# A change to a kernel

A Trainium2 kernel in raw Bass. Each change is traced through the code before it is run; then its result is given, and at the end why.

## The inputs

From the reference program:

~~~python
kernel_name = 'mk_adaln_d1_jaxref_r4_dd7f69'
_drawn_inputs = setup_inputs
def setup_inputs(seed: int=0):
    np.random.seed(seed)
    _w = jnp.asarray
    def _L0_attn_setup():
        import jax, jax.numpy as jnp
        import numpy as np
        BH = 32
        BW = 32
        key = jax.random.key(seed)
        k1, k2, k3, k4 = jax.random.split(key, 4)
        B, S, K, N = (2, 512, 1024, 1024)
        data = jax.random.normal(k1, (B, S, K), dtype=jnp.float32)
        weight = jax.random.normal(k2, (N, K), dtype=jnp.float32) * 0.02
        bias = jax.random.normal(k3, (N,), dtype=jnp.float32) * 0.02
        Nb, Kb = (N // BH, K // BW)
        block_on = jax.random.uniform(k4, (Nb, Kb)) < 0.3
        mask = jnp.repeat(jnp.repeat(block_on, BH, axis=0), BW, axis=1).astype(jnp.int32)
        return {'data': data, 'mask': mask, 'weight': weight, 'bias': bias}
    _L0_attn_in = _L0_attn_setup()
    def _L0_ffn_setup():
        import jax, jax.numpy as jnp
        import numpy as np
        D_MODEL = 1024
        D_FF = 2752
        def _dequant_matmul(x, w_int, s):
            w = w_int.astype(jnp.float32) * s
            return x @ w.T
        key = jax.random.key(seed)
        ks = jax.random.split(key, 7)
        x = jax.random.normal(ks[0], (4, 512, D_MODEL), dtype=jnp.float32)
        gate_w = jax.random.randint(ks[1], (D_FF, D_MODEL), -128, 128, dtype=jnp.int32)
        up_w = jax.random.randint(ks[2], (D_FF, D_MODEL), -128, 128, dtype=jnp.int32)
        down_w = jax.random.randint(ks[3], (D_MODEL, D_FF), -128, 128, dtype=jnp.int32)
        gate_s = jax.random.uniform(ks[4], (D_FF, 1), dtype=jnp.float32) * 0.01
        up_s = jax.random.uniform(ks[5], (D_FF, 1), dtype=jnp.float32) * 0.01
        down_s = jax.random.uniform(ks[6], (D_MODEL, 1), dtype=jnp.float32) * 0.01
        return {'x': x, 'gate_w': gate_w, 'gate_s': gate_s, 'up_w': up_w, 'up_s': up_s, 'down_w': down_w, 'down_s': down_s}
    _L0_ffn_in = _L0_ffn_setup()
    _L0_c = _w((lambda *s: np.random.randn(*s).astype(np.float32) * 0.05)(1, 1024))
    _L0_wmod = _w((lambda *s: np.random.randn(*s).astype(np.float32) * 0.05)(1024, 6 * 1024) * 1024 ** (-0.5))
    _d = {'L0_attn_data': _L0_attn_in['data'], 'L0_attn_mask': _L0_attn_in['mask'], 'L0_attn_weight': _L0_attn_in['weight'], 'L0_attn_bias': _L0_attn_in['bias'], 'L0_ffn_gate_w': _L0_ffn_in['gate_w'], 'L0_ffn_gate_s': _L0_ffn_in['gate_s'], 'L0_ffn_up_w': _L0_ffn_in['up_w'], 'L0_ffn_up_s': _L0_ffn_in['up_s'], 'L0_ffn_down_w': _L0_ffn_in['down_w'], 'L0_ffn_down_s': _L0_ffn_in['down_s'], 'L0_c': _L0_c, 'L0_wmod': _L0_wmod}
    _x0 = _d['L0_attn_data']
    _d['L0_attn_data'] = jax.random.normal(jax.random.fold_in(jax.random.key(seed), 1), (1, 2048, 1024), dtype=_x0.dtype)
    del _x0
    return _d
def setup_inputs(seed=0):
    import zlib
    import numpy as np
    out = dict(_drawn_inputs(seed))
    spreads = {}
    factors = {'L0_attn_bias': 7.937}
    for name, (base, spread) in spreads.items():
        noise = np.random.default_rng([zlib.crc32(name.encode()), seed]).standard_normal(out[name].shape)
        drawn = base * np.exp(spread * noise) if base else spread * noise
        out[name] = jnp.asarray(drawn.astype(out[name].dtype))
    for name, factor in factors.items():
        out[name] = (out[name] * factor).astype(out[name].dtype)
    return out
~~~

## The kernel

This version passes the check below. Parts that the changes do not touch are left out, as marked.

~~~python
from contextlib import ExitStack
import concourse.bass as bass
from concourse import mybir
F32 = mybir.dt.float32
F16 = mybir.dt.float16
I32 = mybir.dt.int32
ALU = mybir.AluOpType
ACT = mybir.ActivationFunctionType
AXX = mybir.AxisListType.X
P = 128
EPS = 1e-5
GATE_FLOOR = 0.25
def adaln_kernel(nc, data, mask, weight, bias, gate_w, gate_s, up_w, up_s, down_w, down_s, c_in, wmod, out):
    T, D = data.shape[1], data.shape[2]
# ... lines 15 to 17 left out
    KT = D // P
    KA = D // A
    NT = T // P
    H = 512
    FT = F // P
# ... lines 23 to 25 left out
    NB = D // Q
    FC = 3
# ... lines 28 to 34 stand in the diff
    NC = 7
    HE = NC * 2 * H
# ... lines 37 to 51 left out
    mod_v = wmod.rearrange("(p t) n -> p t n", p=P)
    with ExitStack() as ctx:
        ctx.enter_context(nc.allow_non_contiguous_dma(reason="the scales of the weights, once, 22 KB"))
        def sem(name):
            return ctx.enter_context(nc.semaphore(name))
        small = ctx.enter_context(nc.sbuf_tensor("small", [P, SMALL], F32))
        ident = ctx.enter_context(nc.sbuf_tensor("ident", [P, P], F32))[:, :]
        WORK = nc.sbuf_bytes_remaining // 64 * 64
        work = ctx.enter_context(nc.sbuf_tensor("work", [P, WORK // 4], F32))
        def at(o, nbytes, dt=F32):
            assert o % 4 == 0 and nbytes % 4 == 0 and o + nbytes <= WORK, (o, nbytes, WORK)
            v = work[:, o // 4:(o + nbytes) // 4]
            return v if dt == F32 else v.bitcast(dt)
# ... lines 65 to 68 left out
        O_WC = O_BC0 + NJ * 2 * HE
        O_STG = O_WC + 3 * SLOT_B
        O_TRN = O_STG + 2 * 4 * D
        O_GBS = O_TRN + 4 * D
# ... lines 73 to 83 left out
        gbs = at(O_GBS, 4 * D)
# ... lines 85 to 104 left out
        tb = at(o, 4 * D)
# ... lines 106 to 115 left out
        wc = [at(ow, SLOT_B, F16).rearrange("p (m c f) -> p m c f", m=NC, c=NJ)
              for ow in (O_WC, O_WC + SLOT_B, O_WC + 2 * SLOT_B, O_X1)]
# ... lines 118 to 120 left out
        h2o = [[at(O_GA + 4 * H * (2 * k + half), 4 * H, F16).rearrange("p (j s t) -> p s j t", j=NJ, s=2)
                for half in range(2)] for k in range(2)]
# ... lines 123 to 128 stand in the diff
        QL = 2 * NT - 1
        HQ = H // 2
        h2i = [at(oh, HB, F16).rearrange("p (c t) -> p c t", t=P) for oh in (2 * (FT + 1) * D, O_X, O_X + HB)]
        assert 2 * (FT + 1) * D + HB <= O_WC
        io = [at(O_X + 2 * HB + 4 * H * k, 4 * H) for k in range(4)]
        tmp = at(O_X + 2 * HB + 4 * 4 * H, 4 * H)
        PIECE = KT * H
        unit16 = [at(4 * PIECE * k, 4 * PIECE) for k in range(5)]
        late = at(O_X + 4 * KT * D + 2 * 4 * D, 4 * PIECE)
        mid = at(O_Z1 + 4 * D, 4 * PIECE)
        o = 5 * 4 * PIECE
        msum = at(o, 4 * NB * KT)
        o += 4 * NB * KT
# ... lines 142 to 148 stand in the diff
        assert 4 * D <= 2 * D + 4 * H and 4 * P <= 2 * H
        acc = [acc_a, gbs, acc_a, hf[0], acc_a, gbs]
# ... lines 151 to 156 left out
        def cols(n):
            used[0] += n
            assert used[0] <= SMALL
            return small[:, used[0] - n:used[0]]
        NF = FT + 1
        cvec = cols(KT)
        csil = cols(KT)
        colm = cols(4 * KT)
        sgs = cols(NF)
        sus = cols(NF)
        mag = cols(NF)
        bnst = [cols(12) for _ in range(2)]
        mv = [[cols(2)] * 6, [cols(2) for _ in range(6)]]
        ve = [cols(1) for _ in range(2)]
        rstd = [[cols(1)] * 6, [cols(1) for _ in range(6)]]
        mhalf = cols(1)
        eps = cols(1)
        one = cols(1)
        two = cols(1)
# ... lines 176 to 190 stand in the diff
        tail_bank = [bank[6], bank[7]]
        down_bank = [(bank[6], bank[7]), (bank[0], bank[1]), (bank[2], bank[3]), (bank[4], bank[5])]
        consts_set = sem("consts_set")
        c_loaded = sem("c_loaded")
        silu_c_done = sem("silu_c_done")
# ... lines 196 to 208 stand in the diff
        mask_total = sem("mask_total")
        mask_bits = sem("mask_bits")
        w_masked = [sem(f"w_masked{r}") for r in range(KT)]
        w_turned = sem("w_turned")
        wT_ready = sem("wT_ready")
# ... lines 214 to 217 left out
        bounds_in = sem("bounds_in")
        bounds_out = sem("bounds_out")
# ... lines 220 to 267 left out
        scaled = sem("scaled")
        res_ready = sem("res_ready")
# ... lines 270 to 276 stand in the diff
        GROUPS += [(c, b) for c in range(SK, FT - SK) for b in range(2)]
        GROUPS += [(c, b) for b in range(2) for c in range(FT - SK, FT)]
        NG = len(GROUPS)
        TAIL_BEFORE = {GROUPS.index((FT - SK, 1)): 0, NG - 1: 1}
# ... lines 281 to 284 left out
        UNITS = [("gu", c, g) for c in range(SK) for g in range(2)]
        NDN = FC * (D // P) + 1
        turned_in = {}
        FREE = {4: 4, 5: 5, 6: 6}
        for k in range(NG):
            turned_in[k] = []
            for u in range(2 * SK, 2 * FT + 1):
                if k == (FREE[u // 2] if u // 2 in FREE else u - 6):
                    turned_in[k].append(len(UNITS))
                    UNITS.append(("gu", u // 2, u % 2) if u < 2 * FT else ("tail", FT, 0))
            v = k - 7
            if 0 <= v < NDN:
                turned_in[k].append(len(UNITS))
                UNITS.append(("dn", v // FC, v % FC) if v < NDN - 1 else ("dnl", 0, 0))
        NUNIT = len(UNITS)
        assert NUNIT == 2 * FT + 1 + NDN
        UNIT_INC = 16 * A
        def unit_count(u):
            n = 0
# ... lines 304 to 308 left out
        dn_index = {u: n for n, u in enumerate(w for w in range(NUNIT) if UNITS[w][0] in ("dn", "dnl"))}
        TAIL_UNIT = [k[0] for k in UNITS].index("tail")
        MID = {3: 0, 6: 1, 7: 3, 8: 5, 9: 6, **{t: t - 2 for t in range(10, NT + 1)}}
        END = {6: 2, 7: 4, 9: 7}
        SUMS_AT = {6: 1, 7: 3, 8: 5, 10: 7, **{t: t - 2 for t in range(11, LAST + 1, 2)}}
# ... lines 314 to 323 left out
        def tb_of(r):
            return tb_late if r in (2, 3) else tb
        def wait_summed(eng, m):
            n = SUMMED.index(m) + 1
            eng.wait_ge(dve_summed, n + sum(1 for k in SUMMED[:n] if 6 <= k < 10))
        def mask_rows(eng, r):
            w = wst[r].rearrange("p (b i) -> p b i", i=Q)
            bits = msum[:, NB * r:NB * (r + 1)].rearrange("p (b o) -> p b o", o=1).to_broadcast([P, NB, Q])
            eng.tensor_tensor(w, w, bits, ALU.mult).then_inc(w_masked[r], 1)
# ... lines 333 to 339 left out
        def _(sp):
            def load_x(t):
                sp.dma_start(xt[par(t)], x_v[t]).then_inc(x_loaded[par(t)], 16)
            def load_piece(m):
                if m in (4, 6):
                    sp.wait_ge(row_summed, m // 2 - 1)
                elif m in (5, 7):
# ... lines 347 to 356 stand in the diff
                kind, c, g = UNITS[u]
# ... lines 358 to 360 left out
                for a in range(A):
# ... lines 362 to 364 left out
                    elif kind == "tail":
# ... lines 366 to 368 left out
                    elif kind == "dn":
# ... lines 370 to 376 left out
            load_piece(0)
            load_piece(1)
            load_x(1)
            load_piece(2)
            load_piece(3)
            for g in range(2):
                for r in range(4 * g, 4 * g + 4):
                    sp.dma_start(mst[r], m_v[r]).then_inc(m_loaded[r], 16)
                for r in TURNS[4 * g:4 * g + 4]:
                    sp.dma_start(wst[r], w_v[r]).then_inc(w_loaded[r], 16)
                if g == 0:
                    load_piece(4)
                    load_piece(5)
# ... lines 390 to 393 left out
            load_piece(6)
            load_piece(7)
            sp.wait_ge(w_turned, 2 * KT)
            sp.dma_start(gab, bias.rearrange("(o n) -> o n", o=1).to_broadcast([P, D])).then_inc(bias_loaded, 16)
            load_piece(8)
            load_piece(9)
# ... lines 400 to 404 left out
            for t in range(1, NT + 1):
                if t <= LAST - 3:
# ... lines 407 to 416 stand in the diff
                load_unit(u)
# ... lines 418 to 421 left out
            sp.wait_ge(lo_ready, NT)
# ... lines 423 to 428 stand in the diff
            sp.wait_ge(down_stored, 16 * NDN)
# ... lines 430 to 436 left out
            last_of_blk = [GROUPS.index((FT - 1, b)) for b in range(2)]
# ... lines 438 to 478 left out
        def _(pool):
            pool.memset(small[:, :], 0.0).then_inc(consts_set, 1)
            pool.memset(ident, 0.0).then_inc(consts_set, 1)
# ... lines 482 to 499 left out
            def rstd_of(L, n):
                pool.wait_ge(mv_done[L], n + 1)
                pool.tensor_tensor(ve[L], mv[L][place(n)][:, 1:2], eps, ALU.add).then_inc(ve_done[L], 1)
                pool.wait_ge(ve_done[L], n + 1)
                pool.tensor_tensor(rstd[L][place(n)], ve[L], mhalf, ALU.pow).then_inc(rstd_done[L], 1)
            def add_bias(t):
                pool.wait_ge(x_loaded[par(t)], 16 * (t // 2) + 16)
                pool.tensor_tensor(xg[par(t)], xt[par(t)], gab, ALU.add).then_inc(xg_ready, 1)
# ... lines 508 to 534 left out
            def pair_sums(c):
                w = wc[c % NWC]
                pool.wait_ge(unit_cast, UNITS.index(("gu", c, 1)) + 1)
                pool.tensor_tensor(w[:, S1], w[:, S3], w[:, A22], ALU.add).then_inc(pool_sum, 1)
                pool.wait_ge(pool_sum, 3 * c + 1)
                pool.tensor_tensor(w[:, S2], w[:, S1], w[:, A11], ALU.subtract).then_inc(pool_sum, 1)
                pool.tensor_tensor(w[:, S3], w[:, A11], w[:, S3], ALU.subtract).then_inc(pool_sum, 1)
# ... lines 542 to 553 stand in the diff
                    pool.dma_start(bc_d[(t - 12) // 2], stage.rearrange("p m s e -> p (m s e)")).then_inc(stage_stored, 16)
                if t == 0:
                    pool.wait_ge(ga_ready, 1)
                    pool.wait_ge(x_copied, 2)
                    for i in range(2):
                        pool.tensor_tensor(xg[i], xg[i], gab, ALU.add).then_inc(xg_ready, 1)
                if t in SUMS_AT:
                    sums(SUMS_AT[t])
                if t <= LAST:
                    rstd_of(1, t)
                if t <= LAST:
                    pool.wait_ge(x1_ready, t + 1)
                if t <= LAST - 2:
# ... lines 567 to 576 stand in the diff
                pool.wait_ge((lo1_ready, lo2_ready)[half], g + 1)
# ... lines 578 to 593 left out
            for g in range(NG + 1):
# ... lines 595 to 597 left out
                if g:
                    store_h2(g - 1, 0)
                    for u in turned_in[g - 1]:
                        if u in dn_index:
                            store_down(u)
                    store_h2(g - 1, 1)
                if g == 1:
                    sums(LAST)
# ... lines 606 to 610 left out
        def _(act):
            act.wait_ge(consts_set, NCONST)
            act.wait_ge(c_loaded, 16)
            act.activation(csil, cvec, ACT.Silu).then_inc(silu_c_done, 1)
            for v in range(2):
                act.wait_ge(row_summed, v + 1)
                act.activation(acc[v][:, 0:H], rowsum[v], ACT.Copy).then_inc(row_copied, 1)
            act.wait_ge(acc_used, 2)
            act.activation(colm[:, 0:KT], colp[:, 0:KT], ACT.Copy).then_inc(cols1_ready, 1)
            act.activation(colm[:, KT:2 * KT], colp[:, KT:2 * KT], ACT.Copy, bias=1.0).then_inc(cols1_ready, 1)
            act.wait_ge(cols1_ready, 2)
            def shift_scale(dst, src, L):
                for c in range(KT):
                    last = act.activation(dst[:, c, :], src[:, c, :], ACT.Identity,
                                          scale=colm[:, (2 * L + 1) * KT + c:(2 * L + 1) * KT + c + 1],
                                          bias=colm[:, 2 * L * KT + c:2 * L * KT + c + 1])
                return last
# ... lines 628 to 634 left out
            def evacuate(t):
                act.wait_ge(attn_done, t + 1)
                act.activation(x1[t], pA[:, 2 * t:2 * t + 2, :].rearrange("p h n -> p (h n)"), ACT.Copy)\
# ... lines 638 to 640 left out
            for n in range(2 * KT):
# ... lines 642 to 648 stand in the diff
                    act.wait_ge(lo_ready, 2)
                elif r >= 6:
                    act.wait_ge(lo_ready, r if r % 2 == 0 else r - 1)
                shift_scale(hf_of(r)[par(r)].rearrange("p (c t) -> p c t", c=KT), z2T_c, 1).then_inc(hf_ready, 1)
# ... lines 653 to 660 stand in the diff
                if r % 2 == 0:
                    act.wait_ge(hf_ready, r + 1)
                    if r in (10, 12):
                        act.wait_ge(stage_stored, 16 * (r - 8) // 2)
                    if r == 14:
                        act.wait_ge(attn_done, NT)
                    act.activation(dst[:, B11:B21 + 1, 0], hf0.rearrange("p (m e) -> p m e", m=2), ACT.Copy)\
                       .then_inc(hi_ready, 1)
                else:
                    act.wait_ge(sums_ready, 4 * (r // 2) + 4)
                    act.activation(dst[:, T1:B22 + 1, 0], hf1.rearrange("p (m e) -> p m e", m=2), ACT.Copy)
                    act.activation(dst[:, T3:T2 + 1, 0], tb_of(r).rearrange("p (m e) -> p m e", m=2), ACT.Copy)
                    act.activation(dst[:, T4, 0], hf0[:, H:2 * H], ACT.Copy).then_inc(hi_ready, 1)
            def cast_unit(u):
# ... lines 675 to 682 stand in the diff
                        act.wait_ge(z_done[1], NT)
# ... lines 684 to 686 left out
                    act.activation(dst.rearrange("p m c f -> p (m c f)"), trn_of(u), ACT.Copy).then_inc(unit_cast, 1)
                elif kind == "tail":
                    act.wait_ge(p3_done, last_group_of(c - NWC) + 1)
                    act.activation(wc[c % NWC][:, 0:2].rearrange("p m c f -> p (m c f)"), trn_of(u), ACT.Copy)\
                       .then_inc(unit_cast, 1)
                else:
                    if dn_index[u]:
                        act.wait_ge(down_stored, 16 * dn_index[u])
                    if kind == "dn":
                        act.activation(dcast[:, 0:CF * P], trn_of(u)[:, 0:CF * P], ACT.Copy).then_inc(unit_cast, 1)
                    else:
                        act.activation(dcast[0:FL, :], trn_of(u)[0:FL, :], ACT.Copy)
                        act.activation(dcast[FL:P, :], trn_of(u)[FL:P, :], ACT.Copy, scale=1.0 / LO).then_inc(unit_cast, 1)
# ... lines 700 to 702 left out
            for t in range(2, NT + 1):
                if 11 <= t <= LAST and t != 13:
                    hi_part(t - 3)
                if t <= LAST - 1:
                    turn_out(t + 1)
                if t == 13:
                    hi_part(t - 3)
# ... lines 710 to 734 left out
            def hi_of(g, half):
# ... lines 736 to 738 left out
                act.activation(h2o[g % 2][half][:, 0], up[half].rearrange("p (j t) -> p j t", j=NJ), ACT.Copy,
# ... lines 740 to 745 left out
            def tail_of(blk, half):
# ... lines 747 to 755 left out
                act.activation(tail_out[lo_h], ps[up_h], ACT.Copy, scale=1.0 / LO)
                act.activation(tail_out[up_h], ps[up_h], ACT.Copy, scale=1.0 / LO).then_inc(tail_hi_ready, 1)
            act.wait_ge(z_done[0], NT)
            act.wait_ge(xg_ready, NT)
            for g in range(NG + 1):
# ... lines 761 to 764 left out
                if g < NG:
                    act.wait_ge(p1_done, g + 1)
                    if g:
                        act.wait_ge(gate1_ready, g)
# ... lines 769 to 776 stand in the diff
                        if u in dn_index:
                            cast_unit(u)
                    silu_of(g - 1, 1)
                if g < NG:
                    act.wait_ge(p6_done, g + 1)
                    if g:
# ... lines 783 to 788 stand in the diff
                    second_input(LAST)
                if g < NG:
# ... lines 791 to 795 left out
                    if g == 0:
                        second_input(LAST - 1)
                        hi_part(LAST - 1)
                    for u in turned_in[g]:
                        if u not in dn_index:
                            cast_unit(u)
            for q in range(QL):
# ... lines 803 to 805 left out
                act.activation(tmp, down_bank[q % 4][0], ACT.Copy).then_inc(tmp_ready, 1)
        @block.tensor
        def _(pe):
            def transpose(L, t):
                z, dst, taken = ((z1, z1T, hT1_ready), (z2, z2T, hf_ready))[L]
                zc = z.rearrange("p (c k) -> p c k", c=KT)
                pe.wait_ge(z_done[L], t + 1)
                if t >= 1:
                    pe.wait_ge(taken, t)
                for c in range(KT):
                    last = pe.transpose(dst[:, c // 4, (c % 4) * P:(c % 4 + 1) * P], zc[:, c], ident)
                last.then_inc(t_done[L], 1)
            def attend(t, h, ks=range(KT)):
                if h == 0:
                    pe.wait_ge(hT1_ready, t + 1)
                    if t in (2, 3):
                        pe.wait_ge(evacuated, t - 1)
                    elif t >= 4:
                        pe.wait_ge(pair_free, t - 3)
                for c in ks:
                    last = pe.matmul(pA[:, 2 * par(t) + h, :], hT1[par(t)][:, c, :], wT[:, c, h * H:(h + 1) * H],
                                     start=(c == 0), stop=(c == KT - 1))
                if h == 1 and c == KT - 1:
                    last.then_inc(attn_done, 1)
            def columns(v, dst):
# ... lines 831 to 836 left out
                for c in range(KT):
                    rhs = share if v < 2 and c < KT // 2 else one
# ... lines 839 to 846 stand in the diff
                last.then_inc(acc_used, 1)
            def mask_total_of(g):
                pe.wait_ge(mask_summed, 4 * g + 4)
                if g:
                    pe.wait_ge(mask_bits, g)
                pe.matmul(sump[g], blk1, msum[:, 4 * NB * g:4 * NB * (g + 1)], start=True, stop=True)\
                  .then_inc(mask_total, 1)
            def row_sum(v):
                pe.wait_ge(piece_loaded[2 * v], 16)
                w = mp[2 * v].rearrange("p (t n) -> p t n", t=KT)
                for t in range(KT):
                    last = pe.matmul(rowsum[v], csil[:, t:t + 1].to_broadcast([P, P]), w[:, t],
                                     start=(t == 0), stop=(t == KT - 1))
                last.then_inc(row_summed, 1)
            def turn_rows(n):
# ... lines 862 to 872 stand in the diff
            pe.wait_ge(silu_c_done, 1)
            row_sum(0)
# ... lines 875 to 882 stand in the diff
            attend(0, 0)
            attend(1, 0, range(0, 4))
            mask_total_of(1)
            attend(1, 0, range(4, KT))
# ... lines 887 to 891 left out
            pe.wait_ge(wT_ready, 2 * KT)
            attend(0, 1)
# ... lines 894 to 900 stand in the diff
                if t == 3:
                    pe.wait_ge(ga_ready, 1)
# ... lines 903 to 909 stand in the diff
                    pe.wait_ge(pair_free, 2)
# ... lines 911 to 914 left out
            def product(ps, b, w, terms, first, done):
                n = len(terms)
                for i, (m, mv_) in enumerate(terms):
                    for c in range(KT // 2):
                        for s in range(2):
                            begin = first and i == 0 and c == 0 and s == 0
                            last = pe.matmul(ps, w[:, m, c], bc[b][:, mv_, s, c], start=begin,
                                             stop=(i == n - 1 and c == KT // 2 - 1 and s == 1), skip_group_check=True)
                last.then_inc(done, 1)
# ... lines 924 to 934 left out
            for g in range(NG):
# ... lines 936 to 940 left out
                if g == 0:
                    pe.wait_ge(lo_ready, 2 * NJ)
                    pe.wait_ge(hi_ready, 2 * NJ)
                    pe.wait_ge(pair_free, LAST - 2)
# ... lines 945 to 966 left out
                if g == 1:
                    transpose(1, LAST)
                pe.wait_ge(snap2_ready, g + 1)
# ... lines 970 to 976 stand in the diff
            def last_down(h):
                hi_bank, lo_bank = down_bank[QL % 4]
                pe.wait_ge(down_read, QL - 3)
                for c in range(FT):
                    last = pe.matmul(lo_bank, h[:, 2 * c + 1, :], wd[:, c, H:D], start=(c == 0), stop=(c == FT - 1))
                last.then_inc(down_done, 1)
                for part in range(2):
# ... lines 984 to 987 left out
                    for c in range(FT + 1):
                        last = pe.matmul(ps[:, cs], h[:, 2 * c, :], wd[:, c, H + HQ * part:H + HQ * (part + 1)],
                                         start=(c == 0), stop=(c == FT))
                    last.then_inc(down_done, 1)
# ... lines 992 to 1015 left out
        def _(dve):
# ... lines 1017 to 1027 left out
            def normalise(L, t):
                z, src = ((z1, xt[par(t)]), (z2, x1_of(t)))[L]
                dve.wait_ge(rstd_done[L], t + 1)
                if t >= 1:
                    dve.wait_ge(t_done[L], t)
                if L:
                    z = z.rearrange("p (c a i) -> p a c i", c=KT, a=A)
                    src = src.rearrange("p (a c i) -> p a c i", c=KT, a=A)
                dve.tensor_scalar(z, src, mv[L][place(t)][:, 0:1], rstd[L][place(t)], ALU.subtract, ALU.mult).then_inc(z_done[L], 1)
            def stats1(t):
                dve.wait_ge(x_loaded[par(t)], 16 * (t // 2) + 16)
                stats(0, t, xt[par(t)])
            def norm1(t):
                stats1(t)
                normalise(0, t)
            def finish(t):
                dve.wait_ge(xg_ready, t + 1)
                dve.tensor_tensor(x1_of(t), x1_of(t), xg[par(t)], ALU.add).then_inc(x1_ready, 1)
                dve.wait_ge(x1_ready, t + 1)
                stats(1, t, x1_of(t))
            def residual(t):
# ... lines 1049 to 1054 left out
                dve.tensor_tensor(x1_of(t), ps, ga, ALU.mult).then_inc(pair_free, 1)
                dve.wait_ge(pair_free, t - 1)
                finish(t)
            def residual_of_evacuated(t):
                dve.wait_ge(evacuated, t + 1)
                link(dve.tensor_tensor(x1[t], x1[t], ga, ALU.mult))
                finish(t)
# ... lines 1062 to 1077 left out
            def lo_part(r):
                dst = combos_of(r)
                hf0, hf1 = hf_of(r)
                dve.wait_ge(hi_ready, r + 1)
                if r % 2 == 0:
                    dve.tensor_tensor(dst[:, B11:B21 + 1, 1], hf0.rearrange("p (m e) -> p m e", m=2),
                                      dst[:, B11:B21 + 1, 0], ALU.subtract).then_inc(lo_ready, 1)
                else:
                    dve.tensor_tensor(dst[:, T1:B22 + 1, 1], hf1.rearrange("p (m e) -> p m e", m=2),
                                      dst[:, T1:B22 + 1, 0], ALU.subtract)
                    dve.tensor_tensor(dst[:, T3:T2 + 1, 1], tb_of(r).rearrange("p (m e) -> p m e", m=2),
                                      dst[:, T3:T2 + 1, 0], ALU.subtract)
                    dve.tensor_tensor(dst[:, T4, 1], hf0[:, H:2 * H], dst[:, T4, 0], ALU.subtract)\
                       .then_inc(lo_ready, 1)
# ... lines 1092 to 1096 left out
            def sum_half(v, h):
                m = 2 * v + h
                dve.wait_ge(piece_loaded[m], 16)
                if v == 2:
                    dve.wait_ge(acc_used, 1)
                if v == 3:
                    dve.wait_ge(w_turned, KT)
                if v == 4:
                    dve.wait_ge(acc_used, 3)
                w = mp[m].rearrange("p (t n) -> p t n", t=KT)
                moved = v in (3, 4)
                dst = w[:, 0] if moved else acc[v][:, h * H:(h + 1) * H]
                link(dve.tensor_scalar(dst, w[:, 0], csil[:, 0:1], None, ALU.mult))
                for t in range(1, KT - 1):
                    link(dve.scalar_tensor_tensor(out=dst, in0=w[:, t], scalar=csil[:, t:t + 1], in1=dst,
                                                  op0=ALU.mult, op1=ALU.add))
                parts = [(dst, w[:, KT - 1], dst)]
                if moved:
                    by_tile = acc[v].rearrange("p (c a i) -> p a c i", c=KT, a=A)
                    parts = [(by_tile[:, 2 * h + k],) + tuple(s[:, k * KA:(k + 1) * KA].rearrange("p (c i) -> p c i", c=KT)
                                                              for s in (w[:, KT - 1], dst)) for k in range(2)]
                for out_, last_row, so_far in parts:
                    dve.scalar_tensor_tensor(out=out_, in0=last_row, scalar=csil[:, KT - 1:KT], in1=so_far,
                                             op0=ALU.mult, op1=ALU.add).then_inc(dve_summed, 1)
# ... lines 1121 to 1133 left out
            norm1(0)
            dve.wait_ge(silu_c_done, 1)
            sum_half(0, 1)
            norm1(1)
            sum_half(1, 1)
            mask_rows_of(0)
            for h in range(2):
                sum_half(2, h)
            mask_rows_of(1)
            norm1(2)
            def gate_a():
                dve.wait_ge(acc_used, 3)
                dve.wait_ge(w_turned, 2 * KT)
                clamp_gate(ga, tb, rowp[0])
                dve.wait_ge(bias_loaded, 16)
                dve.tensor_tensor(gab, gab, ga, ALU.mult).then_inc(ga_ready, 1)
                dve.wait_ge(ga_ready, 1)
            s_b, one_cb = colm[:, 2 * KT:3 * KT], colm[:, 3 * KT:4 * KT]
            def bound_of(k, v):
                m = mag[:, 0:v.shape[1]]
                link(dve.scalar_tensor_tensor(out=m, in0=v, scalar=-1.0, in1=v, op0=ALU.mult, op1=ALU.max))
                dve.tensor_reduce(bmx[:, k:k + 1], m, AXX, ALU.max).then_inc(bounds_in, 1)
                dve.wait_ge(bounds_in, (k + 2) % 4 + 1)
            def cols2():
                dve.wait_ge(acc_used, 5)
                link(dve.tensor_copy(s_b, colp2[:, 0:KT]))
                dve.tensor_scalar(one_cb, colp2[:, KT:2 * KT], 1.0, None, ALU.add).then_inc(cols2_copied, 1)
# ... lines 1161 to 1168 stand in the diff
                    link(dve.tensor_scalar(s.bitcast(I32), p.bitcast(I32), -1.0, float((2 * 127 + top) << 23),
                                           ALU.mult, ALU.add))
                    link(dve.tensor_scalar(inv, p, 2.0 ** -top, None, ALU.mult))
                link(dve.tensor_scalar(b1, bma[:, 0:1], bma[:, 1:2], float(D) ** 0.5, ALU.add, ALU.mult))
                link(dve.tensor_scalar(g1, b1, float(D) ** 0.5 * W_MAX, None, ALU.mult))
                power(b1, p1, s1, i1, 12)
                link(dve.tensor_scalar(u2, g1, bma[:, 3:4], None, ALU.mult))
                link(dve.tensor_scalar(b2, g1, bma[:, 2:3], u2, ALU.mult, ALU.mult))
                power(b2, p2, s2, i2, 14)
                link(dve.tensor_scalar(s2, s2, LO, None, ALU.mult))
                link(dve.tensor_scalar(sgs, sgs, i1, None, ALU.mult))
# ... lines 1180 to 1218 stand in the diff
                    lo_part(6)
# ... lines 1220 to 1225 stand in the diff
                    residual(t)
                if t in END:
# ... lines 1228 to 1235 stand in the diff
                return dve.tensor_tensor(dst, ps, snap, ALU.add)
            def times(g, half):
# ... lines 1238 to 1240 left out
                dve.scalar_tensor_tensor(out=up[half], in0=up[half], scalar=sus[:, c:c + 1], in1=gate[half],
                                         op0=ALU.mult, op1=ALU.mult).then_inc((prod1_ready, prod2_ready)[half], 1)
            def lo_of(g, half):
# ... lines 1244 to 1246 left out
                dve.scalar_tensor_tensor(out=o_[:, 1], in0=o_[:, 0], scalar=-LO,
                                         in1=up[half].rearrange("p (j t) -> p j t", j=NJ),
                                         op0=ALU.mult, op1=ALU.add).then_inc((lo1_ready, lo2_ready)[half], 1)
            def tail_of(blk, half):
# ... lines 1251 to 1254 left out
                dve.scalar_tensor_tensor(out=ps[up_h], in0=ps[up_h], scalar=sus[up_h, FT:NF], in1=tail_silu[up_h],
                                         op0=ALU.mult, op1=ALU.mult).then_inc(tail_prod_ready, 1)
                dve.wait_ge(tail_hi_ready, n + 1)
                dve.scalar_tensor_tensor(out=tail_out[up_h], in0=tail_out[up_h], scalar=-LO, in1=ps[up_h],
                                         op0=ALU.mult, op1=ALU.add).then_inc(tail_ready, 1)
            for g in range(NG + 1):
# ... lines 1261 to 1277 left out
                if g == 0:
                    normalise(1, LAST)
                    lo_part(LAST - 2)
                if g == 1:
                    lo_part(LAST - 1)
# ... lines 1283 to 1308 stand in the diff
                dve.scalar_tensor_tensor(out=tmp, in0=down_bank[q % 4][1], scalar=1.0 / LO, in1=tmp,
                                         op0=ALU.mult, op1=ALU.add).then_inc(down_read, 1)
                dve.wait_ge(down_read, q + 1)
                dve.tensor_tensor(tmp, tmp, gbs[:, (q % 2) * H:(q % 2 + 1) * H], ALU.mult).then_inc(scaled, 1)
                dve.wait_ge(scaled, q + 1)
                dve.wait_ge(x1_loaded[q % 4], 16 * (q // 4) + 16)
                dve.tensor_tensor(io[q % 4], tmp, io[q % 4], ALU.add).then_inc(res_ready, 1)
# ... lines 1316 to 1318 left out
            dve.scalar_tensor_tensor(out=tmp, in0=lo_bank, scalar=1.0 / LO, in1=gbs[:, H:D],
                                     op0=ALU.mult, op1=ALU.mult).then_inc(scaled, 1)
            dve.wait_ge(scaled, QL + 1)
            dve.wait_ge(x1_loaded[QL % 4], 16 * (QL // 4) + 16)
            dve.tensor_tensor(io[QL % 4], tmp, io[QL % 4], ALU.add).then_inc(scaled, 1)
            dve.wait_ge(scaled, QL + 2)
            for part in range(2):
# ... lines 1326 to 1328 left out
                dve.tensor_tensor(tmp[:, cs], ps[:, cs], gbs[:, H + HQ * part:H + HQ * (part + 1)], ALU.mult)\
                   .then_inc(scaled, 1)
                dve.wait_ge(scaled, QL + 3 + part)
                dve.tensor_tensor(io[QL % 4][:, cs], tmp[:, cs], io[QL % 4][:, cs], ALU.add).then_inc(res_ready, 1)
_INS = ['L0_attn_data', 'L0_attn_mask', 'L0_attn_weight', 'L0_attn_bias', 'L0_ffn_gate_w', 'L0_ffn_gate_s',
        'L0_ffn_up_w', 'L0_ffn_up_s', 'L0_ffn_down_w', 'L0_ffn_down_s', 'L0_c', 'L0_wmod']
def kernel(**inputs):
# ... lines 1336 to 1340 left out
    for name in _INS:
        a = np.ascontiguousarray(inputs[name])
        arrays[f"in_{name}"] = a
        args.append(nc.dram_tensor(f"in_{name}", a.shape, mybir.dt.from_np(a.dtype), kind="ExternalInput").ap())
# ... lines 1345 to 1349 left out
~~~

## The check

Each version is built for the chip and then run in the instruction-level simulator with its race detector on. The run must end, and the outputs must be finite and agree with the reference within bounds. A version can fail by a data race, a semaphore race, a deadlock, NaN or inf, wrong values, a read of memory that it has not written, or a refusal by the build. The simulator fills memory that was never written with NaN and refuses most reads of bytes that still belong to an earlier tile. The race detector takes semaphore waits and drains, with what follows from them, as order. Queue order serves between TensorE's matmuls and transposes, except in the row-tile case below; on another engine it does not order a compute instruction's write after an earlier compute instruction's read, whatever the distance. It also counts as data races, when nothing orders them, two engines on one PSUM bank and 32-partition quadrant, reads included; two matmuls from different row tiles of one tiling mode into one bank and quadrant; and two Pool instructions in which different Q7 cores both read or both write the same 16 partitions, the cores being counted from each operand's start partition. A wait on an engine's compute instruction covers its earlier compute instructions. Most reads of SBUF or PSUM bytes last written under another tensor's name are refused, padding included.

## Change 1, to the kernel above

~~~diff
--- before.py
+++ after.py
@@ -28,7 +28,7 @@
     CF = FT // FC
     LO = 2048.0
     W_MAX = 128.0
-    SMALL = 224
+    SMALL = 232
     LAST = NT - 1
     NBLK = 2
     NJ = 4
@@ -123,6 +123,8 @@
         trn_b = at(O_Z1, 4 * D, I32)
         gb_sign = at(O_HF, 4 * D)
         down_s_row = at(O_HF + 4 * D, 4 * D)
+        gb_slice = [tb, gb_sign]
+        SLICE_UNIT, SLICE_GROUP = 9, 4
         wd = at(0, 2 * (FT + 1) * D, F16).rearrange("p (c d) -> p c d", c=FT + 1)
         HB = 2 * (2 * FT + 1) * P
         NH = 3
@@ -142,7 +144,7 @@
         assert o + 2 * 4 * D <= O_GBS and O_X + 4 * KT * D + 2 * 4 * D + 4 * PIECE == O_R2
         mst = [b_[:, D * k:D * (k + 1)].bitcast(I32) for b_ in (late, unit16[4]) for k in range(4)]
         wst = [mid[:, D * k:D * (k + 1)] for k in range(4)] + [ga, gab] + [at(o + 4 * D * k, 4 * D) for k in range(2)]
-        mp = [unit16[k] for k in (0, 1, 2, 3, 0, 1, 2, 3, 4, 0, 1)] + [at(O_WC, 4 * PIECE)]
+        mp = [unit16[k] for k in (0, 1, 2, 3, 0, 1, 2, 3, 4, 0)]
         o = O_GA + 2 * 4 * D
         acc_a = at(o, 4 * D)
         blk1 = at(o + 4 * D, 4 * P)
@@ -176,15 +178,20 @@
         share = cols(1)
         bmx = cols(4)
         bma = cols(4)
+        bdiag = cols(4)
+        brow = cols(1)
         b1, g1, p1, s1, i1, b2, u2, p2, s2, i2 = (cols(1) for _ in range(10))
         pA = ctx.enter_context(nc.psum_tensor("pA", [P, 4, H], F32))
         pB = ctx.enter_context(nc.psum_tensor("pB", [P, 4, H], F32))
         z1T, z2T = pB[:, 0:2, :], pB[:, 2:4, :]
         colp = pB[:, 2, 0:2 * KT]
         colp2 = pA[:, 3, 0:2 * KT]
+        boundT, boundp = pA[:, 3, P:2 * P], pA[:, 3, 3 * P:3 * P + 4]
         sump = [pB[:, 3, 4 * NB * g:4 * NB * (g + 1)] for g in range(2)]
         rowsum = [pA[:, 0, :], pA[:, 2, :]]
-        turned = [pA[:, 1, :], pA[:, 3, :]]
+        turned = [pA[:, 1, :], pA[:, 3, :], pA[:, 0, :], pA[:, 2, :]]
+        def turned_at(u):
+            return turned[u % 4 if u < KT else u % 2]
         rowp = [pB[:, 2:4, :].rearrange("p h n -> p (h n)"), pB[:, 2:4, :].rearrange("p h n -> p (h n)")]
         bank = [pA[:, k, :] for k in range(4)] + [pB[:, k, :] for k in range(4)]
         run_bank, one_bank, five_bank = [bank[0], bank[3]], [bank[1], bank[4]], [bank[2], bank[5]]
@@ -196,13 +203,18 @@
         scales_loaded = sem("scales_loaded")
         bias_loaded = sem("bias_loaded")
         down_s_loaded = sem("down_s_loaded")
-        piece_loaded = [sem(f"piece_loaded{m}") for m in range(12)]
+        piece_loaded = [sem(f"piece_loaded{m}") for m in range(10)]
         row_summed = sem("row_summed")
         row_copied = sem("row_copied")
         evacuated = sem("evacuated")
         dve_summed = sem("dve_summed")
         acc_used = sem("acc_used")
         cols2_copied = sem("cols2_copied")
+        slice_loaded = [sem(f"slice_loaded{k}") for k in range(2)]
+        slice_summed = sem("slice_summed")
+        bounds_turned = sem("bounds_turned")
+        bounds_max = sem("bounds_max")
+        bma_copied = sem("bma_copied")
         m_loaded = [sem(f"m_loaded{r}") for r in range(KT)]
         w_loaded = [sem(f"w_loaded{r}") for r in range(KT)]
         mask_summed = sem("mask_summed")
@@ -270,7 +282,7 @@
         x1_loaded = [sem(f"x1_loaded{k}") for k in range(4)]
         res_stored = [sem(f"res_stored{k}") for k in range(4)]
         last_stored = sem("last_stored")
-        SUMMED = [1, 3, 4, 5, 6, 7, 8, 9, 10, 11]
+        SUMMED = [1, 3, 4, 5, 6, 7, 8, 9]
         TURNS = [0, 2, 1, 3, 4, 6, 5, 7]
         SK = 3
         GROUPS = [(c, b) for b in range(2) for c in range(SK)]
@@ -347,10 +359,8 @@
                     wait_summed(sp, m - 4)
                 elif m == 8:
                     sp.wait_ge(mask_summed, KT)
-                elif m in (9, 10):
-                    wait_summed(sp, m - 5)
-                elif m == 11:
-                    wait_summed(sp, 8)
+                elif m == 9:
+                    wait_summed(sp, 4)
                 dst = mp[m].rearrange("p (t n) -> p t n", t=KT)
                 sp.dma_start(dst, mod_v[:, :, m * H:(m + 1) * H]).then_inc(piece_loaded[m], 16)
             def load_unit(u):
@@ -407,10 +417,8 @@
                     sp.wait_ge(z_done[0], t + 2)
                     sp.wait_ge(xg_ready, t + 2)
                     load_x(t + 3)
-                if t == 2:
-                    load_piece(10)
-                if t == 5:
-                    load_piece(11)
+                if t == 8:
+                    wait_summed(sp, 8)
                 if 8 <= t < 8 + EARLY:
                     load_unit(t - 8)
             for u in range(EARLY, EARLY + 2):
@@ -423,6 +431,11 @@
             sp.wait_ge(hi_ready, NT)
             sp.dma_start(down_s_row, down_s.rearrange("n o -> o n").to_broadcast([P, D])).then_inc(down_s_loaded, 16)
             for u in range(EARLY + 2, NUNIT):
+                if u - SLICE_UNIT in range(KT):
+                    k = u - SLICE_UNIT
+                    if k >= 2:
+                        sp.wait_ge(slice_summed, k - 1)
+                    sp.dma_start(gb_slice[k % 2], mod_v[:, k, 5 * D:6 * D]).then_inc(slice_loaded[k % 2], 16)
                 load_unit(u)
             sp.wait_ge(p3_done, GROUPS.index((FT - 1, 0)) + 1)
             sp.wait_ge(tail_done, 2)
@@ -542,12 +555,12 @@
                 pool.wait_ge(pool_sum, 3 * c + 3)
                 pool.tensor_tensor(w[:, S4], w[:, A12], w[:, S2], ALU.subtract).then_inc(pair_ready, 1)
             rstd_of(0, 2)
+            rstd_of(0, 3)
             for t in range(NT + 1):
-                if t == 5:
-                    pool.wait_ge(bounds_in, 4)
-                    pool.partition_all_reduce(bma, bmx, P, bass.bass_isa.ReduceOp.max).then_inc(bounds_out, 1)
-                if 3 <= t <= LAST - 2:
+                if 6 <= t <= LAST - 2:
                     rstd_of(0, t + 2)
+                if t == 15:
+                    pair_sums(2)
                 if t in (12, 14):
                     pool.wait_ge(lo_ready, t - 2)
                     pool.wait_ge(hi_ready, t - 2)
@@ -567,10 +580,10 @@
                     add_bias(t + 2)
                 if t <= LAST:
                     pool.dma_start(x1_d[t], x1_of(t)).then_inc(x1_late_stored if 2 <= t < 6 else x1_stored[par(t)], 16)
-                if t in (0, 1):
+                if t in (1, 2, 3, 4):
                     rstd_of(0, t + 3)
-                if t in (12, 14, 15):
-                    pair_sums((12, 14, 15).index(t))
+                if t in (12, 14):
+                    pair_sums((12, 14).index(t))
             def store_h2(g, half):
                 c, b = GROUPS[g]
                 pool.wait_ge((hi1_ready, hi2_ready)[half], g + 1)
@@ -642,7 +655,7 @@
                 half, r = n % 2, TURNS[n // 2]
                 act.wait_ge(w_turned, n + 1)
                 act.activation(wT[:, 4 * half:4 * half + 4, P * r:P * (r + 1)],
-                               turned[half].rearrange("p (c n) -> p c n", n=P), ACT.Copy).then_inc(wT_ready, 1)
+                               turned_at(n).rearrange("p (c n) -> p c n", n=P), ACT.Copy).then_inc(wT_ready, 1)
             def second_input(r):
                 act.wait_ge(t_done[1], r + 1)
                 if r in (4, 5):
@@ -653,8 +666,6 @@
             def hi_part(r):
                 dst = combos_of(r)
                 hf0, hf1 = hf_of(r)
-                if r == 2:
-                    wait_summed(act, 10)
                 if r == 8:
                     act.wait_ge(z_done[1], 6)
                     act.wait_ge(x1_late_stored, 16 * 4)
@@ -675,8 +686,6 @@
                 kind, c, g = UNITS[u]
                 act.wait_ge(unit_turned, u + 1)
                 if kind == "gu":
-                    if c == 0 and g == 0:
-                        wait_summed(act, 11)
                     if c == NWC - 1 and g == 0:
                         for k in range(2):
                             act.wait_ge(x1_stored[k], 16 * (NT - 4) // 2)
@@ -769,8 +778,6 @@
                     take(snap1, run_bank[k]).then_inc(snap1_ready, 1)
                     if g == 0:
                         hi_part(LAST - 2)
-                    if g == 2:
-                        hi_part(LAST)
                 if g:
                     hi_of(g - 1, 0)
                     for u in turned_in[g - 1]:
@@ -783,6 +790,8 @@
                         act.wait_ge(gate2_ready, g)
                     take(snap2, run_bank[k]).then_inc(snap2_ready, 1)
                     silu_of(g, 0)
+                    if g == 2:
+                        hi_part(LAST)
                 if g:
                     hi_of(g - 1, 1)
                 if g == 1:
@@ -839,8 +848,11 @@
                     last = pe.matmul(dst[:, c:c + 1], acc[v][:, P * c:P * (c + 1)], rhs, start=True, stop=True)
                 last.then_inc(acc_used, 1)
             def gate_row(v, dst):
-                for h in range(2):
-                    wait_summed(pe, 2 * v + h)
+                if v == 5:
+                    pe.wait_ge(slice_summed, KT)
+                else:
+                    for h in range(2):
+                        wait_summed(pe, 2 * v + h)
                 for h in range(2):
                     last = pe.matmul(dst[:, h * H:(h + 1) * H], two.to_broadcast([P, P]), acc[v][:, h * H:(h + 1) * H],
                                      start=True, stop=True)
@@ -862,11 +874,12 @@
                 r = TURNS[n]
                 pe.wait_ge(w_masked[r], 1)
                 for half in range(2):
-                    if n:
-                        pe.wait_ge(wT_ready, 2 * n + half - 1)
+                    u = 2 * n + half
+                    if u >= 4:
+                        pe.wait_ge(wT_ready, u - 3 if u < KT else u - 1)
                     for c in range(4):
                         d = 4 * half + c
-                        last = pe.transpose(turned[half][:, P * c:P * (c + 1)], wst[r][:, P * d:P * (d + 1)], ident)
+                        last = pe.transpose(turned_at(u)[:, P * c:P * (c + 1)], wst[r][:, P * d:P * (d + 1)], ident)
                     last.then_inc(w_turned, 1)
             pe.wait_ge(consts_set, NCONST)
             transpose(0, 0)
@@ -875,8 +888,8 @@
             row_sum(1)
             columns(0, colp[:, 0:KT])
             columns(1, colp[:, KT:2 * KT])
+            mask_total_of(0)
             transpose(0, 1)
-            mask_total_of(0)
             for n in range(4):
                 turn_rows(n)
             pe.wait_ge(wT_ready, KT)
@@ -894,7 +907,16 @@
             transpose(0, 2)
             attend(1, 1)
             for t in range(2, NT + 1):
-                if t <= LAST:
+                if t == 5:
+                    attend(t, 0, range(0, 3))
+                    pe.wait_ge(bounds_in, 4)
+                    pe.transpose(boundT[0:4, :], bmx, ident).then_inc(bounds_turned, 1)
+                    attend(t, 0, range(3, 6))
+                    pe.wait_ge(bounds_max, 2)
+                    pe.matmul(boundp, one[0:4].to_broadcast([4, P]), bdiag[0:4], start=True, stop=True)\
+                      .then_inc(bounds_out, 1)
+                    attend(t, 0, range(6, KT))
+                elif t <= LAST:
                     attend(t, 0)
                 if t <= LAST - 1:
                     transpose(0, t + 1)
@@ -903,7 +925,7 @@
                 if t in MID:
                     transpose(1, MID[t])
                 if t == 5:
-                    pe.wait_ge(cols2_copied, 1)
+                    pe.wait_ge(bma_copied, 1)
                 if t <= LAST:
                     attend(t, 1)
                 if t == 4:
@@ -970,7 +992,7 @@
                 product(run_bank[k], b, w, [(S3, T3)], False, p7_done)
                 pe.wait_ge(gate1_ready, g + 1)
                 product(one_bank[k], b, w, [(A22, T4)], True, p4_done)
-                if g == 2:
+                if g == SLICE_GROUP + KT + 1:
                     pe.wait_ge(hf_ready, NT)
                     gate_row(5, rowp[1])
             third(NG - 1)
@@ -1161,8 +1183,15 @@
                 dve.wait_ge(cols2_copied, 1)
                 bound_of(0, one_cb)
                 bound_of(1, s_b)
+            def maxima():
+                dve.wait_ge(bounds_turned, 1)
+                dve.tensor_reduce(brow[0:4], boundT[0:4, :], AXX, ALU.max).then_inc(bounds_max, 1)
+                dve.wait_ge(bounds_max, 1)
+                dve.tensor_scalar(bdiag[0:4], ident[0:4, 0:4], brow[0:4], None, ALU.mult).then_inc(bounds_max, 1)
             def scales():
                 dve.wait_ge(bounds_out, 1)
+                dve.tensor_copy(bma, boundp).then_inc(bma_copied, 1)
+                dve.wait_ge(bma_copied, 1)
                 def power(bound, p, s, inv, top):
                     link(dve.tensor_scalar(bound, bound, 2.0 ** -60, 2.0 ** 60, ALU.max, ALU.min))
                     link(dve.tensor_scalar(p.bitcast(I32), bound.bitcast(I32), 0x7F800000, None, ALU.bitwise_and))
@@ -1180,39 +1209,52 @@
                 link(dve.tensor_scalar(sus, sus, i1, s2, ALU.mult, ALU.mult))
                 dve.tensor_scalar(one_cb, one_cb, s1, None, ALU.mult).then_inc(cols2_ready, 1)
                 dve.tensor_scalar(s_b, s_b, s1, None, ALU.mult).then_inc(cols2_ready, 1)
+            def sum_slice(k):
+                dve.wait_ge(slice_loaded[k % 2], 16 * (k // 2 + 1))
+                if k == 0:
+                    dve.tensor_scalar(gbs, gb_slice[0], csil[:, 0:1], None, ALU.mult).then_inc(slice_summed, 1)
+                else:
+                    dve.wait_ge(slice_summed, k)
+                    dve.scalar_tensor_tensor(out=gbs, in0=gb_slice[k % 2], scalar=csil[:, k:k + 1], in1=gbs,
+                                             op0=ALU.mult, op1=ALU.add).then_inc(slice_summed, 1)
             def gate_b():
                 dve.wait_ge(acc_used, 6)
                 clamp_gate(gbs, gb_sign, rowp[1])
                 dve.wait_ge(down_s_loaded, 16)
                 dve.scalar_tensor_tensor(out=gbs, in0=gbs, scalar=i2, in1=down_s_row,
                                          op0=ALU.mult, op1=ALU.mult).then_inc(gb_ready, 1)
+            stats1(3)
             gate_a()
+            normalise(0, 3)
+            residual_of_evacuated(0)
             sum_half(3, 0)
-            residual_of_evacuated(0)
             normalise(1, 0)
-            norm1(3)
             residual_of_evacuated(1)
-            norm1(4)
+            stats1(4)
             dve.wait_ge(scales_loaded, 16 * 2 * (A + 1))
             bound_of(2, sgs)
             bound_of(3, sus)
             sum_half(3, 1)
+            normalise(0, 4)
             residual(2)
-            norm1(5)
+            stats1(5)
+            sum_half(4, 0)
+            normalise(0, 5)
             normalise(1, 1)
-            sum_half(4, 0)
             residual(3)
+            stats1(6)
             sum_half(4, 1)
-            norm1(6)
+            normalise(0, 6)
             residual(4)
             cols2()
-            norm1(7)
+            stats1(7)
+            maxima()
+            normalise(0, 7)
             scales()
             residual(5)
-            sum_half(5, 0)
             for t in range(6, NT + 1):
                 if t <= LAST - 2:
-                    norm1(t + 2)
+                    stats1(t + 2)
                 if t in (6, 7, 8):
                     lo_part(2 * t - 12)
                 if t == 10:
@@ -1220,6 +1262,8 @@
                     lo_part(7)
                 if 11 <= t <= LAST:
                     lo_part(t - 3)
+                if t <= LAST - 2:
+                    normalise(0, t + 2)
                 if t in MID and t > 3 and t <= LAST:
                     normalise(1, MID[t] + 1)
                 if t <= LAST:
@@ -1228,8 +1272,6 @@
                     normalise(1, END[t] + 1)
                 if t in (6, 7, 8):
                     lo_part(2 * t - 11)
-                if t == 9:
-                    sum_half(5, 1)
                 if 9 <= t < 9 + EARLY:
                     turn_unit(t - 9)
             def hi_plus(dst, ps, snap):
@@ -1283,26 +1325,28 @@
                 if g:
                     times(g - 1, 1)
                     lo_of(g - 1, 1)
-                if g == 2:
-                    lo_part(LAST)
                 if g < NG:
                     for u in turned_in[g]:
-                        if u not in dn_index:
+                        if u not in dn_index and g:
                             turn_unit(u)
                     dve.wait_ge(p5_done, g + 1)
                     dve.wait_ge(snap3_ready, g + 1)
                     if g:
                         dve.wait_ge(lo2_ready, g)
                     hi_plus(up[1], five_bank[k], snap3).then_inc(up2_ready, 1)
+                    if g == 2:
+                        lo_part(LAST)
                     dve.wait_ge(p4_done, g + 1)
                     if g:
                         dve.wait_ge(lo1_ready, g)
                     hi_plus(up[0], one_bank[k], snap3).then_inc(up1_ready, 1)
                     times(g, 0)
                     for u in turned_in[g]:
-                        if u in dn_index:
+                        if u in dn_index or g == 0:
                             turn_unit(u)
-                if g == 3:
+                if g - SLICE_GROUP in range(KT):
+                    sum_slice(g - SLICE_GROUP)
+                if g == SLICE_GROUP + KT + 2:
                     gate_b()
             for q in range(QL):
                 dve.wait_ge(tmp_ready, q + 1)
~~~

### Trace

**Step 1. Hunks in order.**
- `SMALL` 224 to 232; new `bdiag` (4 columns), `brow` (1).
- `gb_slice = [tb, gb_sign]`, `SLICE_UNIT, SLICE_GROUP = 9, 4`.
- `mp`, `piece_loaded` and `SUMMED` lose pieces 10 and 11.
- `boundT`, `boundp` in pA bank 3; `turned` gains pA banks 0 and 2, indexed by `turned_at`.
- New semaphores `slice_loaded`, `slice_summed`, `bounds_turned`, `bounds_max`, `bma_copied`.
- SP: pieces 10 and 11 are dropped; `wait_summed(sp, 8)` at t == 8; slice DMAs go in front of units 9 to 16.
- Pool: `partition_all_reduce` removed; `rstd_of(0, ...)` and `pair_sums(2)` moved.
- ACT: `turned_at(n)`; two waits on sums dropped; `hi_part(LAST)` moved within g == 2.
- PE: `gate_row(5)` waits `slice_summed` and moves to g == 13; `turn_rows` waits change; `mask_total_of(0)` moves; the bounds work enters t == 5; the bank 3 wait becomes `bma_copied`.
- DVE: `maxima`, `sum_slice`; `norm1` split into `stats1` and `normalise`; `lo_part(LAST)` moved; `gate_b` moves to g == 14.

**Step 2. Columns.** With KT = 8 and NF = 22, the printed `cols` calls reach 184 columns before the change and 189 after, under 232. `work` shrinks by 32 bytes, before rounding to 64; its total cannot be formed from the printed lines.

**Step 3. Are the four `turned` banks recycled safely?** For u = 0 to 3 the banks are pA 1, 3, 0, 2, with no wait. At u = 4 the bank of u = 0 returns and the wait is `wT_ready >= 1`; at u = 7 it is 4, which covers u = 3. At u = 8 bank 1 returns, last used by u = 4, and the wait is 7. ACT copies from `turned_at(n)` with the same index. Banks 0 and 2 earlier held `rowsum`; `columns(0)` and `columns(1)` come first on PE and read what ACT copied out of them, though their opening waits are left out. `attend(0, 0)` follows `pe.wait_ge(wT_ready, KT)`.

**Step 4. Bounds in bank 3.** At t == 5 `attend(5, 0)` writes bank 2, so bank 3 belongs to the bounds. PE waits `bounds_in >= 4`, which DVE raises after it has read `colp2`. The transpose turns `bmx` [128, 4] into [4, 128]; `maxima` reads it after `bounds_turned`; PE waits `bounds_max >= 2` before writing `boundp`; `attend(5, 1)` waits `bma_copied`. The product of ones [4, 128] with the diagonal [4, 4] gives each maximum on all 128 partitions. No two engines meet in bank 3, and the operands are legal.

**Step 5. Can the new order of statistics jam?** Pool gives `rstd` 2 and 3, then 4 to 7 at the ends of t = 1 to 4, then 8 to 15 from t = 6. `normalise(0, 4)` needs `rstd_done[0] >= 5`, from Pool at t = 1, after `x1_ready >= 2`, which `residual_of_evacuated(1)` raised earlier on DVE. `normalise(0, 7)` needs Pool's t = 4, after `residual(4)`, also earlier. `normalise(0, 7)` also needs `transpose(0, 6)`, which follows the PE's bounds work; `maxima` comes before it on DVE. The single `mv[0]` is never filled a second time before its `normalise`. The load of x tile 3 is in lines left out. On the printed lines this chain runs.

**Step 6. Are the slice buffers free?** SP waits `lo_ready` and `hi_ready` to NT before its last unit loop, so `tb` and the `hf` bytes under `gb_sign` have been read for all 16 tiles. `sum_slice(7)` reads `gb_sign` and `clamp_gate` later writes it; `acc_used >= 6` follows PE's `slice_summed >= KT`, so that order holds. Banks 6 and 7 are next used by the tail, first at group 39, well after `gate_b` at 14.

**Step 7. Does the SP unit loop agree with the order in which DVE consumes units?** First the indices. `UNITS` starts with 2·SK = 6 entries, 0 to 5. The filling loop, with `FREE = {4: 4, 5: 5, 6: 6}`, gives:
- k = 0: unit 6; k = 1: unit 7;
- k = 4: units 8, 9; k = 5: units 10, 11; k = 6: units 12, 13;
- k = 7: the first `dn` unit, 14; k = 8: units 15 and 16.

No `dn` unit comes earlier, since `v = k - 7` is negative. `EARLY` is left out; six units stand before `turned_in` begins, which fits a loop start at EARLY + 2 = 8.

**Step 8. The slice waits by hand.** SP, before `load_unit(u)`, runs k = u − 9, with `sp.wait_ge(slice_summed, k - 1)` when k >= 2. DVE raises `slice_summed` to j + 1 in `sum_slice(j)`, at the end of group g = 4 + j, after the `turn_unit` calls of that group.
- u = 9, 10: slices 0 and 1, no wait on sums.
- u = 11, k = 2: needs 1, raised at the end of g = 4. Unit 11 is turned in g = 5. This runs.
- u = 12, k = 3: needs 2, raised at the end of g = 5. Unit 12 is turned in g = 6. This runs.
- u = 13, k = 4: needs 3, raised by `sum_slice(2)` at the end of g = 6. Unit 13 is itself in `turned_in[6]`.

In group 6 DVE runs `for u in turned_in[g]: if u not in dn_index and g: turn_unit(u)` for units 12 and 13, and only afterwards `sum_slice(g - SLICE_GROUP)`. Could unit 13 arrive another way? `load_unit(13)` is the statement after the slice wait, in SP's program order, so it is not issued until that wait passes. The body of `turn_unit` is left out, but it consumes the unit that `load_unit` fetches and has to wait for it.

So SP waits for `slice_summed >= 3`, DVE waits for unit 13, and the increment to 3 stands behind that wait on DVE. Nothing else increments `slice_summed`.

**Step 9. Could another value of `EARLY` avoid it?** Any loop start at 9 or below reaches u = 13 with the same k. A start of 10 would skip slice 0, and `sum_slice(0)` would then wait on `slice_loaded[0]` out of step with its slices. Neither escapes.

**Step 10. Remaining places.** `hi_part(LAST)` and `lo_part(LAST)` at g == 2 do not wait on each other's later work: ACT runs `hi_part` ahead of snap3, and DVE runs `lo_part` after the sum that reads snap3. `gate_b` at g == 14 is never reached.

**Step 11. Forecast.** The transposes, bounds and statistics are ordered on the printed lines. The certain fault is the cycle between SP's wait for `slice_summed >= 3` in front of unit 13 and DVE's turn of unit 13 in front of `sum_slice(2)`. It does not depend on timing. No race or wrong value was found ahead of it, so the run is expected to stop in group 6.

Verdict before the run: it deadlocks (chance of passing: 6 in 100).

### Result

The version deadlocked.

~~~text
DeadlockException: Deadlock detected!
simulate(): machine quiescent with 45 timeline(s) still parked — deadlock:
  core 0 I-1086: parked on SemWait { wait: SyncWait { sync_type: semaphore, id: 195, ant_name: Some("unit_cast"), wait_mode: sem_ge_imm, wait_value: Some(14), wait_reg: None }, receive_overhead_ns: 35 }
  core 0 I-2040: parked on SemWait { wait: SyncWait { sync_type: semaphore, id: 194, ant_name: Some("unit_turned"), wait_mode: sem_ge_imm, wait_value: Some(14), wait_reg: None }, receive_overhead_ns: 8 }
  core 0 I-221: parked on SemWait { wait: SyncWait { sync_type: semaphore, id: 124, ant_name: Some("slice_summed"), wait_mode: sem_ge_imm, wait_value: Some(3), wait_reg: None }, receive_overhead_ns: 0 }
  core 0 I-4243: parked on SemWait { wait: SyncWait { sync_type: semaphore, id: 212, ant_name: Some("up2_ready"), wait_mode: sem_ge_imm, wait_value: Some(7), wait_reg: None }, receive_overhead_ns: 29 }
[cut]
~~~

## Trying a fix

Step 8 of the trace found this cycle. SP's I-221 is parked on `slice_summed` 3; I-2040 wants `unit_turned` 14 and I-1086 `unit_cast` 14, both of unit 13. Slices can follow the pace of two units per group; only two buffers exist.

~~~diff
--- before.py
+++ after.py
@@ -125,5 +125,5 @@
         down_s_row = at(O_HF + 4 * D, 4 * D)
         gb_slice = [tb, gb_sign]
-        SLICE_UNIT, SLICE_GROUP = 9, 4
+        SLICE_UNIT, SLICE_GROUP = 17, 9
         wd = at(0, 2 * (FT + 1) * D, F16).rearrange("p (c d) -> p c d", c=FT + 1)
         HB = 2 * (2 * FT + 1) * P
@@ -432,6 +432,6 @@
             sp.dma_start(down_s_row, down_s.rearrange("n o -> o n").to_broadcast([P, D])).then_inc(down_s_loaded, 16)
             for u in range(EARLY + 2, NUNIT):
-                if u - SLICE_UNIT in range(KT):
-                    k = u - SLICE_UNIT
+                if u - SLICE_UNIT in range(0, 2 * KT, 2):
+                    k = (u - SLICE_UNIT) // 2
                     if k >= 2:
                         sp.wait_ge(slice_summed, k - 1)
~~~

Slice k now precedes unit 17 + 2k, turned in group 9 + k, and waits for a sum made in group 7 + k. With likely two staging buffers its load is reachable after group 7 + k, before `sum_slice(k)` in group 9 + k. `gate_row(5)` moves to 18 and `gate_b` to 19, before the tail at 39. A hidden race, or reuse of the slice bytes in left-out lines, remains the risk. Chance of passing: 80 in 100.

The patched version passed the check.

The run confirms that the patch cures the deadlock; the patched version was not run on a chip. The spacing and the constants were not tested apart. By the group numbers, spacing from 9, 4 already puts the wait for 3 before unit 17, so the constants likely only move sums and `gate_b` five groups later. A third slice buffer alone would not do: with a slice still in front of every unit from 9, the wait before unit 16 would ask for 5 sums, and the fifth is made in group 8 after unit 16 is turned. "a sum made in group 7 + k" holds from k = 2. The two staging buffers are a guess at left-out lines.

## Why change 1 failed

An increment must not lie behind a wait that depends on it. The rule comes from the code: SP issues in program order, and DVE sums one slice per group after turning that group's units. Before the change, pieces 10 and 11 were loaded whole, outside the last unit loop, so no release of a slice buffer stood in front of a unit. The semaphores are the program's own, so a chip would hang too (not run).

The trace in hindsight. The forecast was right, and step 8 decided it. Steps 7 and 9 rest partly on `EARLY`, which is left out, and step 8 on the unseen body of `turn_unit`; the result fits DVE waiting there for the loaded unit, though DVE's own parked line is not among those printed. Step 3's opening waits of `columns`, step 5's load of x tile 3 and step 10's place of snap3 on ACT also lie in left-out lines; the first run got past them to group 6. It did not reach what follows, such as `gate_b`. The patched version passed, which supports these steps and the slice sums, with `gate_b` at group 19 in place of 14.

To carry over. When a stream of loads is interleaved into a queue by unit index while its buffers are released once per group, tabulate which units each group consumes, and check that no release wait stands in front of a unit that the releasing engine needs first.
